# A change to a kernel

A Trainium2 kernel in raw Bass. Each change is traced through the code before it is run; then its result is given, and at the end why.

## The inputs

From the reference program:

~~~python
kernel_name = 'mk_decoder_postln_d2_seqx_r4_00c96a'
~~~

The reference program's inputs, by name, type and shape:

~~~text
x: float32 [16, 256, 256]
ctx_1024: float32 [16, 256, 256]
itok_BxSx64_0_2047: int32 [16, 256, 64]
L0_attn_W_in: float32 [256, 1024]
L0_attn_conv_w: float32 [512, 4]
L0_attn_conv_b: float32 [512]
L0_attn_W_xproj: float32 [512, 96]
L0_attn_W_dt: float32 [64, 512]
L0_attn_b_dt: float32 [512]
L0_attn_A_log: float32 [512, 16]
L0_attn_Dp: float32 [512]
L0_attn_W_out: float32 [512, 256]
L0_xattn_W_q: float32 [256, 256]
L0_xattn_W_kv_down: float32 [128, 256]
L0_xattn_W_kv_up: float32 [512, 128]
L0_xattn_W_out: float32 [256, 256]
L0_ffn_ln1_g: float32 [256]
L0_ffn_ln1_b: float32 [256]
L0_ffn_w1: float32 [1024, 256]
L0_ffn_b1: float32 [1024]
L0_ffn_ln2_g: float32 [1024]
L0_ffn_ln2_b: float32 [1024]
L0_ffn_w2: float32 [256, 1024]
L0_ffn_b2: float32 [256]
L1_attn_head_mask: float32 [16]
L1_attn_qkv_w: float32 [768, 256]
L1_attn_qkv_b: float32 [768]
L1_attn_fc_w: float32 [256, 256]
L1_attn_fc_b: float32 [256]
L1_xattn_Wq: float32 [256, 1024]
L1_xattn_Wkv: float32 [256, 2048]
L1_xattn_Wo: float32 [1024, 256]
L1_xattn_bo: float32 [256]
L1_ffn_router_w: float32 [256, 8]
L1_ffn_w_gate: float32 [8, 256, 128]
L1_ffn_w_up: float32 [8, 256, 128]
L1_ffn_w_down: float32 [8, 128, 256]
L1_ffn_ws_gate: float32 [256, 256]
L1_ffn_ws_up: float32 [256, 256]
L1_ffn_ws_down: float32 [256, 256]
~~~

## The kernel

This version passes the check below. Parts that the changes do not touch are left out, as marked.

~~~python
from contextlib import ExitStack
import numpy as np
import concourse.bass as bass
from concourse import mybir
F32 = mybir.dt.float32
BF16 = mybir.dt.bfloat16
I32 = mybir.dt.int32
ALU = mybir.AluOpType
ACT = mybir.ActivationFunctionType
AX = mybir.AxisListType.X
P = 128
B, T, D = 16, 256, 256
TT = T // P
KD = D // P
DI, NS, TAPS, RANK = 512, 16, 4, 64
# ... lines 16 to 21 left out
VW = H * 17 + 16
# ... lines 23 to 44 left out
def at(i, per, n):
    return i * per + n
def merged(first, second, order):
    ahead, turns = order
    pieces = {"x": first, "y": second}
    next(first), next(second)
    for _ in range(ahead):
        next(first)
# ... lines 53 to 80 left out
RESIDENT = [
# ... lines 82 to 87 left out
    ("wq1", (P, KD, 512), F32), ("wk1", (P, KD, 512), F32), ("wv1", (P, KD, D), F32),
# ... lines 89 to 93 left out
def build(nc, dram, out):
    ctx = ExitStack()
    with ctx:
# ... lines 97 to 100 left out
        W = {name: sb(name, shape, dt) for name, shape, dt in RESIDENT}
        first = 0
        for name, shape in COLUMNS:
            n = int(np.prod(shape))
            W[name] = W["columns"][:, first:first + n]
            if len(shape) > 1:
                W[name] = W[name].rearrange("p (a b) -> p a b", b=shape[1])
            first += n
# ... lines 109 to 128 left out
        VP0, VP1 = sb("VP0", (P, TT, VW)), sb("VP1", (P, TT, VW))
        nm0, nm1 = sb("nm0", (P, TT, P)), sb("nm1", (P, TT, P))
# ... lines 131 to 160 left out
        def in_x(start, shape, dt=F32):
# ... lines 162 to 164 left out
        xc, zs, conv = in_x(EARLY, (M, T)), in_x(EARLY + 1024, (M, T)), in_x(EARLY + 2048, (M, T))
        taps = [in_x(EARLY + 3072 + 512 * k, (2, T)) for k in range(TAPS - 1)]
        yT, csb = in_x(2048, (M, T)), in_x(EARLY + 5120, (2, T))
        bsb = in_x(1536, (2, T))
        dtr = in_x(4096, (T,))
        sp_x, sp_e, sp_l = conv, in_x(EARLY + 3072, (M, T)), in_x(EARLY + 4096, (M, T))
        sp_u = in_x(0, (M, T))
        hbuf = [in_x(3328 + 512 * s, (2, T)) for s in range(HSLOTS)]
        dt_rep = [in_x(7436 + 256 * s, (T,)) for s in range(SLOTS)]
        dtx_rep = [in_x(9484 + 256 * s, (T,)) for s in range(SLOTS)]
        oh_hi, oh_lo = in_x(4352, (P, 32), BF16), in_x(10508, (P, 16), BF16)
        cnt = in_x(6400, (P, 16), BF16)
        ix = [in_x(4608 + 128 * s, (P,)) for s in range(6)]
        ixi = [a.bitcast(I32) for a in ix]
        hib, lob = in_x(11536, (P, 2), BF16), in_x(11664, (P, 2), BF16)
        fh, qb, qT, hn = in_x(0, (TT, FF)), in_x(2048, (TT, FF), BF16), in_x(3072, (KF, T), BF16), in_x(4096, (TT, D))
        fb1, ln2g, ln2b = in_x(7436, (FF,)), in_x(8460, (FF,)), in_x(9484, (FF,))
# ... lines 182 to 189 left out
        ps = ctx.enter_context(nc.psum_tensor("ps", [P, 8, 512], F32))
        def bank(n, a=None):
            ap = ps[:, n, :]
            return ap.rearrange("p (a b) -> p a b", a=a or 2)
# ... lines 194 to 198 left out
        wide_cross, wide_moe, down_cross, down_moe = (
            sem("wide_cross"), sem("wide_moe"), sem("down_cross"), sem("down_moe"))
# ... lines 201 to 212 left out
        pads, decay_ready, dbx, h_ready, hc_ready, y_ps, y_done = (
            sem("pads"), sem("decay_ready"), sem("dbx"), sem("h_ready"), sem("hc_ready"), sem("y_ps"), sem("y_done"))
# ... lines 215 to 227 left out
        gate_ps, up_ps, w_ps, gu_silu, moe_t, moe_h = (
            sem("gate_ps"), sem("up_ps"), sem("w_ps"), sem("gu_silu"), sem("moe_t"), sem("moe_h"))
        batch_done, mask_turned = sem("batch_done"), sem("mask_turned")
        b_sb, dbx_pool = sem("b_sb"), sem("dbx_pool")
        class Attention:
            def __init__(self, tag, base, masked=False, first_pair=0, VP=None, NM=None, place=None, other_keys=0):
                self.base, self.masked, self.first_pair = base, masked, first_pair
                self.VP, self.NM = VP, NM
                if place:
                    self.QT, self.KT = place(0, (4, T)), (place(1024, (4, T)), place(other_keys, (4, T)))
                    self.PT, self.junk = place(2048, (8, TT, T)), place(2048, (8, T))
                    self.OTu = self.QT
                    self.On, self.OT = place(6144, (TT, D)), place(6656, (KD, T))
                    self.ckvT = place(7168, (T,))
                    self.rinv = sb(tag + "_rinv", (P, TT, 4, 4))
                    self.oT_ps, self.norm = sem(tag + "_oT_ps"), sem(tag + "_norm")
                    self.on_ps, self.oT = sem(tag + "_on_ps"), sem(tag + "_oT")
                else:
                    self.kevac, self.rsum = sem(tag + "_kevac"), sem(tag + "_rsum")
                    self.ln, self.shift = sem(tag + "_ln"), sem(tag + "_shift")
                if masked:
                    self.weighed = sem(tag + "_weighed")
                self.proj = sem(tag + "_proj")
                self.evac = sem(tag + "_evac")
                self.vevac = sem(tag + "_vevac")
                self.s_ps = sem(tag + "_s_ps")
                self.rmax = sem(tag + "_rmax")
                self.shift_ps = sem(tag + "_shift_ps")
                self.shifted = sem(tag + "_shifted")
                self.sT_ps = sem(tag + "_sT_ps")
                self.probs = sem(tag + "_probs")
                self.pv = sem(tag + "_pv")
                self.o = sem(tag + "_o")
            def pair_bank(self, u):
# ... lines 262 to 268 stand in the diff
        block = ctx.enter_context(nc.Block())
        @block.sync
        def _(sp):
            def store_rows(i, what, src, half):
                rows = scratch[i % 2, what][:, 512 * half:512 * half + 512]
                return sp.dma_start(rows, src[:, 2 * half:2 * half + 2].rearrange("p m t -> p (m t)"))
            def spread_rows(i, what, k, dst):
                m, e, j = k // 8, k // 4 % 2, k % 4
                first = 32 * j + 16 * e
                rows = scratch[i % 2, what][first:first + 16, T * m:T * m + T]
                return sp.dma_start(dst, rows.unsqueeze(1).to_broadcast([16, 8, T]))
            def load_x(i):
                sp.dma_start(xh[:, i % 2], dram["x"][i].rearrange("a p d -> p a d")).then_inc(x_loaded, 16)
            def load_xT(i):
                sp.dma_start(xTx[:], dram["xT"][i].rearrange("a p d -> p a d")).then_inc(xT_loaded, 16)
            def load_choices(i):
                sp.dma_start(idx[:], dram["idx"][i]).then_inc(idx_loaded, 16)
            def load_ctx(i):
                sp.dma_start(ctxT[:, i % 2], dram["ctxT"][i].rearrange("a p d -> p a d")).then_inc(ctx_loaded[i % 2], 16)
            def load_wide_cross():
                for dst, name in ((wq2, "wq2"), (wk2, "wk2"), (wv2, "wv2")):
                    sp.dma_start(dst, dram[name]).then_inc(wide_cross, 16)
            def load_wide_moe():
                for dst, name in ((wgate, "wgate"), (wup, "wup")):
                    sp.dma_start(dst, dram[name]).then_inc(wide_moe, 16)
            def first_half(i):
# ... lines 295 to 343 left out
                if i + 1 < B:
                    sp.wait_ge(digit_step, at(i, DIGIT_STEPS, DIGIT_STEPS))
                    load_choices(i + 1)
                    sp.wait_ge(att0.proj, at(i, 4, 4))
                    load_xT(i + 1)
            def second_half(i):
                yield
                if i + 2 < B:
                    sp.wait_ge(att2.proj, at(i, 12, 8))
                    load_ctx(i + 2)
                yield
                sp.wait_ge(att2.proj, at(i, 12, 12))
# ... lines 356 to 392 left out
        def _(pe):
# ... lines 394 to 402 left out
            def counted(i, first, last):
                for r in range(first, last):
# ... lines 405 to 454 left out
                              dtr[0:RANK + 2 * NS, :], start=True, stop=True)
                last.then_inc(xdbl, 1)
                yield
                for half in range(2):
                    last = mm(bank(2)[:, half, :], W["rep"][0:RANK + 2 * NS, half, :],
                              dtr[0:RANK + 2 * NS, :], start=True, stop=True)
                last.then_inc(xdbl, 1)
            def mamba(i):
                yield from counts_by_key(i)
                for n in range(UNITS // 4):
                    yield
                    if n == 0:
                        pe.wait_ge(dt_x, at(i, 2, 1))
                        if i:
                            pe.wait_ge(X.sum_read, at(i - 1, 3, 3))
                    if n == 4:
                        pe.wait_ge(y_done, at(i, 2, 1))
                    pe.wait_ge(hc_ready, at(i, UNITS, 4 * n + 4))
                    m, e = n // 2 % 2, n % 2
                    for half in range(2):
                        for j in range(4):
                            last = mm(bank(0)[32 * j:32 * j + 32, m, :], W["sely"][:, e, :],
# ... lines 477 to 485 stand in the diff
            def latent(i):
                yield
                if i == 0:
                    pe.wait_ge(w_rest, 16 * (len(RESIDENT) - FIRST))
                pe.wait_ge(ctx_loaded[i % 2], at(i // 2, 16, 16))
                for k in range(KD):
# ... lines 492 to 498 stand in the diff
                for tt in range(TT):
                    last = mm(bank(3)[:, tt, :], att0.ckvT[:, tt * P:(tt + 1) * P], W["wv0"][:], start=True, stop=True)
# ... lines 501 to 514 stand in the diff
                b0 = a.base
# ... lines 516 to 525 stand in the diff
                        for own in (True, False):
                            for j in range(2):
                                r = slice(64 * j, 64 * j + 64)
                                rows, first = (mask, 0) if own else (mask_other, 64)
                                mm(ps[:, b + j, :], W["identb"][r, first:first + P], rows[r].rearrange("p q k -> p (q k)"),
                                   start=own, stop=False)
                    for qt in range(TT):
                        for j in range(2):
                            r = slice(64 * j, 64 * j + 64)
                            last = mm(ps[:, b + j, qt * T:(qt + 1) * T], a.QT[r, t, qt * P:(qt + 1) * P], a.KT[u % 2][r, t, :],
                                      start=not a.masked, stop=not a.masked or qt == TT - 1)
                    last.then_inc(a.s_ps, 1)
                yield
                pe.wait_ge(a.rmax, at(i, 8, 8))
                for qt in range(TT):
                    last = tr(ps[:, b0, qt * P:(qt + 1) * P], a.NM[:, qt, :], W["ident"][:])
                last.then_inc(a.shift_ps, 1)
                yield
                pe.wait_ge(a.shifted, i + 1)
                ready = a.weighed if a.masked else a.probs
                def scores(n):
                    t, e = n // 4, n % 4 // 2
                    if n >= 2:
                        pe.wait_ge(a.probs, at(i, 16, n - 1))
                    for kt in range(TT):
                        for j in range(2):
                            r = slice(64 * j, 64 * j + 64)
                            last = mm(ps[:, a.sT_bank(n + j), kt * T:(kt + 1) * T], a.KT[e][r, t, kt * P:(kt + 1) * P],
                                      a.QT[r, t, :], start=True, stop=True)
# ... lines 555 to 595 left out
            def ffn(i):
# ... lines 597 to 635 left out
                for tt, b in enumerate((3, 2)):
                    yield
                    if more and tt == 0:
                        pe.wait_ge(cnt_sb, at(i + 1, 4, 2))
                    pe.wait_ge(f_q, at(i, 4, tt + 3))
                    for k in range(KF):
                        last = tr(ps[:, b, :].bitcast(BF16).rearrange("p (k t) -> p k t", t=P)[:, k, :],
                                  qb[:, tt, k * P:(k + 1) * P], W["identb"][:, 0:P])
                    last.then_inc(f_qT_ps, 1)
                for tt in range(TT):
                    yield
                    if more and tt == 0:
                        pe.wait_ge(dt_x, at(i + 1, 2, 1))
                    pe.wait_ge(f_qT, at(i, 3, tt + 2))
                    for k in range(KF):
                        last = mm(bank(0)[:, tt, :], qT[:, k, tt * P:(tt + 1) * P], w2q[:, k, :],
                                  start=(k == 0), stop=(k == KF - 1))
                last.then_inc(X.sum_ps, 1)
                if more:
                    yield from c_and_b(i + 1)
                    yield from counted(i + 1, 2, 4)
                    yield from counts_turned(i + 1)
                else:
                    yield from [None] * 4
            def self_attention(i):
                yield
# ... lines 662 to 668 stand in the diff
                            last = mm(bank(first + t // 2)[:, t % 2, :], w[:, k, t * P:(t + 1) * P], xTy[:, k, :],
                                      start=(k == 0), stop=(k == KD - 1))
                    last.then_inc(att1.proj, 1)
                yield
                pe.wait_ge(att1.vevac, at(i, 2, 1))
                for tt in range(TT):
                    for k in range(KD):
                        last = mm(bank(4)[:, tt, :], xTy[:, k, tt * P:(tt + 1) * P], W["wv1"][:, k, :],
# ... lines 677 to 683 stand in the diff
                yield
                pe.wait_ge(wide_cross, at(i, 48, 48))
                pe.wait_ge(ctx_loaded[i % 2], at(i // 2, 16, 16))
                for n, b in enumerate((5, 6, 7, 5)):
                    yield
                    if n == 3:
                        pe.wait_ge(a.kevac, at(i, 4, 1))
                    for t in (2 * n, 2 * n + 1):
                        for k in range(KD):
                            last = mm(bank(b)[:, t % 2, :], wk2[:, k, t * P:(t + 1) * P], ctxT[:, i % 2, k, :],
                                      start=(k == 0), stop=(k == KD - 1))
                    last.then_inc(a.proj, 1)
                for n, b in enumerate((6, 7, 5, 6)):
                    yield
                    if n < 3:
                        pe.wait_ge(a.kevac, at(i, 4, n + 2))
                    else:
                        pe.wait_ge(a.vevac, at(i, 4, 1))
                    for k in range(KD):
                        last = mm(ps[:, b, :], ctxT[:, i % 2, k, n // 2 * P:(n // 2 + 1) * P],
                                  wv2[:, k, n % 2 * 512:(n % 2 + 1) * 512], start=(k == 0), stop=(k == KD - 1))
                    last.then_inc(a.proj, 1)
# ... lines 706 to 726 stand in the diff
                        for g in range(2):
                            r = slice(64 * g, 64 * g + 64)
                            last = mm(ps[:, a.pair_bank(u) + g, qt * T:(qt + 1) * T], QT2[r, u, qt * P:(qt + 1) * P],
                                      KT2[r, u, :], start=True, stop=True)
                    last.then_inc(a.s_ps, 1)
                yield
                pe.wait_ge(a.shift, i + 1)
                turned_shift = ps[:, 4, 0:P].bitcast(BF16)
                for qt in range(TT):
                    last = tr(turned_shift[:, qt * P:(qt + 1) * P], shiftb[:, qt, :], W["identb"][:, 0:P])
                last.then_inc(a.shift_ps, 1)
                yield
                pe.wait_ge(a.shifted, i + 1)
                def scores(n):
                    t = n // 2
                    both = [(slice(64 * g, 64 * g + 64), a.sT_bank(n + g)) for g in range(2)]
                    if n >= 2:
                        pe.wait_ge(a.probs, at(i, 16, n - 1))
                    for r, b in both:
                        mm(bank(b), W["selx"][r, t, :], shiftT[r, :].unsqueeze(1).to_broadcast([64, TT, T]),
                           start=True, stop=False)
                    for kt in range(TT):
                        for r, b in both:
                            last = mm(ps[:, b, kt * T:(kt + 1) * T], KT2[r, t, kt * P:(kt + 1) * P], QT2[r, t, :],
                                      start=False, stop=kt == TT - 1)
                            if kt == TT - 1:
                                last.then_inc(a.sT_ps, 1)
                def times_v(t):
                    pe.wait_ge(a.probs, at(i, 16, 2 * t + 2))
                    if t >= 2 and t % 2 == 0:
                        pe.wait_ge(a.o, at(i, 4, t // 2))
                    for kt in range(TT):
                        for g in range(2):
                            n, h = 2 * t + g, 8 * g + t
                            last = mm(ps[64 * g:64 * g + 64, 4, t % 2 * T:(t % 2 + 1) * T],
                                      VV[:, kt, 64 * h:64 * h + 64], PT64[:, n % WSLOTS, kt, :],
                                      start=(kt == 0), stop=(kt == TT - 1))
                    last.then_inc(a.pv, 1)
                for n in range(0, 16, 2):
                    yield
                    scores(n)
                    if n >= 4:
                        yield
                        times_v(n // 2 - 2)
                yield
                times_v(6)
# ... lines 773 to 783 stand in the diff
            def moe(i):
                yield
                x_transposed(Y, Y.x_ready, at(i, 2, 2), at(i, 3, 3), 7, xh[:, i % 2])
                for tt in range(TT):
                    for k in range(KD):
                        last = mm(ps[:, 6, tt * E:(tt + 1) * E], xTy[:, k, tt * P:(tt + 1) * P], W["router"][:, k, :],
                                  start=(k == 0), stop=(k == KD - 1))
                last.then_inc(r_ps, 1)
                def tiles(c):
                    return (8, 9) if c == 0 else (2 * c - 2, 2 * c - 1)
                def gate_or_up(c, b, w):
                    for j, f in enumerate(tiles(c)):
                        for k in range(KD):
                            last = mm(bank(b)[:, j, :], w[:, k, f * P:(f + 1) * P], xTy[:, k, :],
                                      start=(k == 0), stop=(k == KD - 1))
                    return last
                def weights(c, b):
                    for j, e in enumerate(tiles(c)):
                        last = mm(bank(b)[:, j, :], W["selx"][:, e, :], wT[:], start=True, stop=True)
                    return last
                yield
                pe.wait_ge(wide_moe, at(i, 32, 32))
                gate_or_up(0, 4, wgate).then_inc(gate_ps, 1)
# ... lines 807 to 823 left out
                yield
                pe.wait_ge(gu_silu, at(i, 5, 2))
                gate_or_up(2, 6, wgate).then_inc(gate_ps, 1)
                yield
                pe.wait_ge(moe_t, at(i, 5, 2))
                gate_or_up(2, 7, wup).then_inc(up_ps, 1)
                weights(2, 4).then_inc(w_ps, 1)
                yield
                pe.wait_ge(moe_h, at(i, 4, 1))
                gate_or_up(3, 5, wgate).then_inc(gate_ps, 1)
                yield
                pe.wait_ge(gu_silu, at(i, 5, 3))
                gate_or_up(3, 6, wup).then_inc(up_ps, 1)
                yield
                pe.wait_ge(moe_t, at(i, 5, 3))
                weights(3, 7).then_inc(w_ps, 1)
                pe.wait_ge(moe_h, at(i, 4, 2))
                gate_or_up(4, 4, wgate).then_inc(gate_ps, 1)
                yield
                pe.wait_ge(gu_silu, at(i, 5, 4))
                gate_or_up(4, 5, wup).then_inc(up_ps, 1)
                yield
                pe.wait_ge(moe_t, at(i, 5, 4))
# ... lines 847 to 858 stand in the diff
            def all_first():
                pe.wait_ge(w_front, 16 * FRONT)
                pe.wait_ge(xT_loaded, 16)
                pe.wait_ge(setup_v, 5)
                for n in range(3):
                    projected(0, n)
                for _ in counted(0, 0, 4):
                    pass
                pe.wait_ge(cnt_sb, 4)
                projected(0, 3)
                pe.wait_ge(quant_v, 2)
                pe.wait_ge(w_first, 16 * (FIRST - FRONT))
                mm(ps[:, 4, 0:2], W["ones"][:], wscale[:, 0:2], start=True, stop=True).then_inc(setup_t, 1)
                for piece in (low_rank, c_and_b, counts_turned):
                    for _ in piece(0):
                        pass
                for i in range(B):
                    yield from mamba(i)
                    yield from latent(i)
                    yield from ffn(i)
            def all_second():
                for i in range(B):
                    yield from self_attention(i)
# ... lines 882 to 885 left out
        def _(act):
# ... lines 887 to 896 left out
            def rstd_guess_of(S, i, c, n):
# ... lines 898 to 900 left out
                f(S.rstd[:], S.lnv[:], ACT.Exp, scale=-0.5).then_inc(S.rstd_guess, 1)
            def xT_copy(S, dst, b, nth):
                act.wait_ge(S.xT_ps, nth)
                f(dst[:], bank(b), ACT.Copy).then_inc(S.xT_ready, 1)
            def count_copy(i, r):
                act.wait_ge(cnt_ps, at(i, 4, r + 1))
                f(cnt[0:32, 32 * r:32 * r + 32, :], ps[0:32, 3, :].rearrange("p (q l) -> p q l", l=16),
                  ACT.Copy).then_inc(cnt_sb, 1)
            def conv_products(i, half):
# ... lines 910 to 912 left out
                for j in range(2):
                    m = 2 * half + j
                    f(conv[:, m, :], bank(half)[:, j, :], ACT.Identity, bias=W["convb"][:, m:m + 1],
                      scale=W["convw"][:, m, TAPS - 1:TAPS])
                    for k in range(TAPS - 1):
                        late = TAPS - 1 - k
                        last = f(taps[k][:, j, late:T], bank(half)[:, j, 0:T - late], ACT.Copy,
                                 scale=W["convw"][:, m, k:k + 1])
# ... lines 921 to 929 left out
            def dt_rank(i):
                act.wait_ge(xdbl, at(i, 3, 1))
                f(dtr[0:RANK + 2 * NS, :], ps[0:RANK + 2 * NS, 0, 0:T], ACT.Copy).then_inc(dtr_sb, 1)
            def c_copy(i):
                act.wait_ge(xdbl, at(i, 3, 2))
                f(csb, bank(1), ACT.Copy).then_inc(c_sb, 1)
                act.wait_ge(xdbl, at(i, 3, 3))
                f(bsb, bank(2), ACT.Copy).then_inc(b_sb, 1)
            def softplus_parts(i, half):
# ... lines 939 to 947 left out
                f(sp_e[:, ms], sp_e[:, ms], ACT.Exp, scale=-1.0).then_inc(dt_exp, 1)
                act.wait_ge(dt_exp, at(i, 2, half + 1))
                f(sp_l[:, ms], sp_e[:, ms], ACT.Ln, bias=onec[:, 0:1]).then_inc(dt_ln, 1)
            def mamba(i, c, before):
# ... lines 952 to 954 left out
                    before.close()
                for k in range(UNITS):
                    yield
                    table(EXP_LN)
                    act.wait_ge(rep_dt[k % SLOTS], at(i, 64, 16 * (k // SLOTS + 1)))
                    if k < 2:
                        act.wait_ge(pads, at(i, 2, k + 1))
                    if k >= 2:
                        act.wait_ge(h_ready, at(i, UNITS, k - 1))
                    for half in range(2):
                        last = f(ps[:, 1 + 2 * (k % 2), half * T + 1:(half + 1) * T], dt_rep[k % SLOTS][:, 1:T], ACT.Exp,
                                 scale=aneg[:, k, half:half + 1])
                    last.then_inc(decay_ready, 1)
            def latent(i, c):
                yield
                act.wait_ge(att0.proj, at(i, 4, 1))
                f(att0.ckvT, ps[:, 3, 0:T], ACT.Copy).then_inc(att0.evac, 1)
                yield
                rstd_guess_of(X, i, c, 1)
                yield
                act.wait_ge(att0.proj, at(i, 4, 2))
                for t, b in enumerate((0, 0, 2, 2)):
# ... lines 977 to 983 stand in the diff
                yield
# ... lines 985 to 991 stand in the diff
                b0 = a.base
                def output(t):
                    act.wait_ge(a.pv, at(i, 4, t + 1))
                    f(a.OTu[:, t, :], bank(b0)[:, t % 2, :], ACT.Copy).then_inc(a.o, 1)
                for n in range(16):
                    yield
                    table(EXP_LN)
                    act.wait_ge(a.sT_ps, at(i, 16, n + 1))
                    if n >= 8 and n % 4 == 0:
                        act.wait_ge(a.pv, at(i, 4, n // 4 - 1))
                    f(a.PT[:, n % 8].rearrange("p k q -> p (k q)"), ps[:, a.sT_bank(n), :], ACT.Exp).then_inc(a.probs, 1)
                    if n >= 9 and n % 4 == 1:
                        output(n // 4 - 2)
                yield
                output(2)
                yield
                output(3)
                yield
                act.wait_ge(a.on_ps, i + 1)
                f(a.OT, bank(b0 + 3), ACT.Copy).then_inc(a.oT, 1)
            def ffn(i, c):
                more = i + 1 < B
# ... lines 1014 to 1025 left out
                f(qT[:, 0:KD, :], ps[:, 3, :].bitcast(BF16).rearrange("p (k t) -> p k t", t=T)[:, 0:KD, :],
                  ACT.Copy).then_inc(f_qT, 1)
# ... lines 1028 to 1041 left out
                yield
                if more:
                    dt_rank(i + 1)
                for half in range(2):
                    yield
                    if more:
                        softplus_parts(i + 1, half)
                    yield
                    if more:
                        count_copy(i + 1, half)
                for tt, b in enumerate((3, 2)):
                    yield
                    act.wait_ge(f_qT_ps, at(i, 3, tt + 2))
                    f(qT[:, :, tt * P:(tt + 1) * P], ps[:, b, :].bitcast(BF16).rearrange("p (k t) -> p k t", t=P),
                      ACT.Copy).then_inc(f_qT, 1)
                yield
                if more:
                    c_copy(i + 1)
                for r in (2, 3):
                    yield
                    if more:
                        count_copy(i + 1, r)
            def self_attention(i, c):
# ... lines 1065 to 1076 stand in the diff
                for n, b in enumerate((5, 6, 7, 5)):
                    yield
                    act.wait_ge(a.proj, at(i, 12, n + 1))
                    f(KT2[:, 2 * n:2 * n + 2, :], bank(b), ACT.Copy).then_inc(a.kevac, 1)
                    if n == 0:
                        yield
                        rstd_guess_of(Y, i, c, 1)
                for n, b in enumerate((6, 7, 5, 6)):
                    yield
                    act.wait_ge(a.proj, at(i, 12, n + 5))
# ... lines 1087 to 1093 stand in the diff
                def output(j):
                    act.wait_ge(a.pv, at(i, 8, 2 * j + 2))
                    f(OT2[:, 2 * j:2 * j + 2, :], bank(4), ACT.Copy).then_inc(a.o, 1)
                for u in range(8):
                    yield
                    table(EXP_LN)
                    act.wait_ge(a.rmax, at(i, 8, u + 1))
                    if u >= 2:
                        act.wait_ge(a.rsum, at(i, 8, u - 1))
                    for qt in range(TT):
                        for g in range(2):
                            last = f(junk2[:, 4 * (u % 2) + 2 * qt + g], ps[:, a.pair_bank(u) + g, qt * T:(qt + 1) * T], ACT.Exp,
                                     bias=rmax[:, qt, g, u:u + 1], accum_out=rsum[:, qt, g, u:u + 1])
                    last.then_inc(a.rsum, 1)
                yield
                table(EXP_LN)
                act.wait_ge(a.rsum, at(i, 8, 8))
                f(rsum[:], rsum[:], ACT.Ln).then_inc(a.ln, 1)
                yield
                act.wait_ge(a.shift_ps, i + 1)
                f(shiftT[:], ps[:, 4, 0:P].bitcast(BF16), ACT.Copy).then_inc(a.shifted, 1)
                for n in range(16):
                    yield
# ... lines 1117 to 1129 left out
            def moe(i, c):
# ... lines 1131 to 1138 left out
                for n, b in enumerate((4, 6, 6, 5, 4)):
# ... lines 1140 to 1145 left out
                    if n == 1:
                        yield
                        act.wait_ge(wT_ps, i + 1)
                        f(wT[:], ps[:, 4, 0:P].bitcast(BF16), ACT.Copy).then_inc(wT_sb, 1)
# ... lines 1150 to 1212 left out
        def _(v):
# ... lines 1214 to 1218 left out
            def constants():
# ... lines 1220 to 1229 left out
                for buf, value in ((VP0, 1.0), (VP1, 1.0), (nm0, 0.0), (nm1, 0.0), (shiftb, 0.0), (wsplit, 0.0)):
# ... lines 1231 to 1352 left out
            def mamba(i, c, before, dt_steps):
# ... lines 1354 to 1367 left out
                def gate(pair):
# ... lines 1369 to 1374 left out
                    tt_(yT[:, 2 * pair:2 * pair + 2, :], zs[:, 2 * pair:2 * pair + 2, :], y, ALU.mult).then_inc(y_done, 1)
# ... lines 1376 to 1394 left out
                        yield
                    if k % 4 == 3:
                        v.wait_ge(dbx_pool, at(i, UNITS // 4, k // 4 + 1))
                    else:
                        v.wait_ge(dbx, at(i, 24, k // 4 * 3 + k % 4 + 1))
                    v.wait_ge(decay_ready, at(i, UNITS, k + 1))
                    nc.vector.tensor_tensor_scan(flat(hbuf[k % HSLOTS]), ps[:, 1 + 2 * (k % 2), :], flat(hbuf[k % HSLOTS]),
                                                 0.0, ALU.mult, ALU.add).then_inc(h_ready, 1)
                    if k == 18:
                        gate(0)
                yield
                gate(1)
                for k in range(TAPS - 1):
                    nc.vector.memset(taps[k][:, :, 0:TAPS - 1 - k], 0.0)
                v.wait_ge(x_loaded, at(i, 16, 16))
                yield from residual_norm(X, i, c, 1, 1, bank(1), X.x_ready)
            def latent(i, c):
                yield from narrow_attention(i, c, att0, None)
                yield from residual_norm(X, i, c, 2, 2, bank(0), X.x_ready)
            def narrow_attention(i, c, a, copy_values):
                b0 = a.base
                at_nm = a.NM.rearrange("p q (g r) -> p g q r", r=32)
# ... lines 1417 to 1429 stand in the diff
                if a.masked:
                    for n in range(16):
                        yield
                        v.wait_ge(a.probs, at(i, 16, n + 1))
                        stt(a.PT[:, n % 8], a.PT[:, n % 8], 4.0, cntk[:], ALU.min, ALU.mult).then_inc(a.weighed, 1)
                yield
                for qt in range(TT):
                    v.wait_ge(a.oT_ps, at(i, 2, qt + 1))
                    o = ps[:, b0 + 1 + qt, :].rearrange("p (t g r) -> p t g r", g=4, r=32)
                    c.link(nc.vector.reciprocal(a.rinv[:, qt], o[:, :, :, 16]))
                    tt_(a.On[:, qt, :].rearrange("p (g t d) -> p t g d", g=4, t=4), o[:, :, :, 0:16],
                        a.rinv[:, qt].unsqueeze(3).to_broadcast([P, 4, 4, 16]), ALU.mult).then_inc(a.norm, 1)
            def ffn(i, c, next_steps):
                x = xh[:, i % 2]
                yield
                v.wait_ge(X.x_ready, at(i, 3, 2))
                yield from normalised(X, i, c, 3, x, hn, D, W["ln1g"][:], W["ln1b"][:])
                for tt in range(TT):
                    c.did(scaled(X, x, hn, tt, W["ln1g"][:], W["ln1b"][:]))
                c.settle()
                yield from quantised(i, c, hn, D, 2)
                yield
# ... lines 1452 to 1473 left out
                    yield from dt_half(next_steps, i + 1, 0)
                else:
                    yield from [None] * 2
                for r in (2, 3):
                    yield
                    if i + 1 < B:
                        one_hots(r)
                yield
                c.link(tt_(x, x, W["fb2"][:].unsqueeze(1).to_broadcast([P, TT, D]), ALU.add))
            def ffn_end(i):
                x = xh[:, i % 2]
                c = Chain(v, end_step, i, END_STEPS)
                v.wait_ge(X.sum_ps, at(i, 3, 3))
                for tt in range(TT):
                    last = stt(x[:, tt, :], bank(0)[:, tt, :], small[:, 4, tt:tt + 1], x[:, tt, :], ALU.mult, ALU.add)
                last.then_inc(X.sum_read, 1)
                v.wait_ge(X.sum_read, at(i, 3, 3))
                yield from normalised(X, i, c, 5, x, x, D)
                for tt in range(TT):
                    last = scaled(X, x, x, tt)
                last.then_inc(X.x_ready, 1)
                c.close()
# ... lines 1496 to 1502 stand in the diff
                last.then_inc(att1.vevac, 1)
                def self_values():
                    v.wait_ge(att1.proj, at(i, 3, 3))
                    for t in range(TT):
                        last = tt_(heads(VP1)[:, t], bank(4)[:, t, :].rearrange("p (h d) -> p h d", d=16),
                                   W["vb1"][:].rearrange("p (h d) -> p h d", d=16), ALU.add)
                    last.then_inc(att1.vevac, 1)
                yield from narrow_attention(i, c, att1, self_values)
                c.link(tt_(x, x, W["ob1"][:].unsqueeze(1).to_broadcast([P, TT, D]), ALU.add))
                yield from residual_norm(Y, i, c, 1, 1, bank(4), Y.x_ready)
            def cross_attention(i, c):
                a = att2
                x = xh[:, i % 2]
                for u in range(8):
                    yield
                    v.wait_ge(a.s_ps, at(i, 8, u + 1))
                    b = a.pair_bank(u)
                    nc.vector.tensor_reduce(rmax[:, :, :, u].rearrange("p q g -> p g q"),
                                            ps[:, b:b + 2, :].rearrange("p g (q k) -> p g q k", k=T),
                                            AX, ALU.max, negate=True).then_inc(a.rmax, 1)
                part = lambda n: shiftb[:].rearrange("p q (g r) -> p q g r", r=64)[:, :, :, 8 * n:8 * n + 8]
                yield
# ... lines 1525 to 1533 left out
            def moe(i, c):
# ... lines 1535 to 1565 left out
                for n in range(5):
# ... lines 1567 to 1577 left out
                    tt_(mhT[:, f0:f0 + 2, :], t1[:, n % 2], bank(ws[n]), ALU.mult).then_inc(moe_h, 1)
# ... lines 1579 to 1616 left out
def layouts(a):
# ... lines 1618 to 1670 left out
    return {
# ... lines 1672 to 1687 left out
        "wq1": tiles(heads16(qkv[:, 0].reshape(D, D).T)), "wk1": tiles(heads16(qkv[:, 1].reshape(D, D).T)),
# ... lines 1689 to 1711 left out
~~~

## The check

Each version is built for the chip and then run in the instruction-level simulator with its race detector on. The run must end, and the outputs must be finite and agree with the reference within bounds. A version can fail by a data race, a semaphore race, a deadlock, NaN or inf, wrong values, a read of memory that it has not written, or a refusal by the build. The simulator fills memory that was never written with NaN and refuses most reads of bytes that still belong to an earlier tile.

## Change 1, to the kernel above

~~~diff
--- before.py
+++ after.py
@@ -262,7 +262,7 @@
                 return self.base + 2 * ((u + self.first_pair) % 2)
             def sT_bank(self, n):
                 return self.base + 1 + n % 3
-        att0 = Attention("lat", 0, True, 0, VP0, nm0, in_x, 10508)
+        att0 = Attention("lat", 0, True, 1, VP0, nm0, in_x, 10508)
         att1 = Attention("self", 4, False, 1, VP1, nm1, in_y, 7424)
         att2 = Attention("cross", 4)
         heads = lambda vp: vp[:, :, 0:17 * H].rearrange("p t (h d) -> p t h d", d=17)[:, :, :, 0:16]
@@ -477,9 +477,10 @@
                                       hbuf[(4 * n + j) % HSLOTS][:, half, :], start=(e + half == 0), stop=(e + half == 2))
                     last.then_inc(y_ps, 1)
                 yield
-                pe.wait_ge(y_done, at(i, 2, 2))
                 for tt in range(TT):
                     for m in range(M):
+                        if tt == 0 and m == 2:
+                            pe.wait_ge(y_done, at(i, 2, 2))
                         last = mm(bank(1)[:, tt, :], yT[:, m, tt * P:(tt + 1) * P], W["wout"][:, m, :],
                                   start=(m == 0), stop=(m == M - 1))
                 last.then_inc(X.sum_ps, 1)
@@ -492,7 +493,7 @@
                     last = mm(ps[:, 3, 0:T], W["wdown0"][:, k, :], ctxT[:, i % 2, k, :], start=(k == 0), stop=(k == KD - 1))
                 last.then_inc(att0.proj, 1)
                 yield
-                pe.wait_ge(att0.evac, at(i, 3, 1))
+                pe.wait_ge(att0.evac, at(i, 5, 1))
                 for t, b in enumerate((0, 0, 2, 2)):
                     last = mm(bank(b)[:, t % 2, :], W["wk0"][:, t * P:(t + 1) * P], att0.ckvT, start=True, stop=True)
                 last.then_inc(att0.proj, 1)
@@ -501,14 +502,15 @@
                 last.then_inc(att0.proj, 1)
                 yield
                 x_transposed(X, X.x_ready, at(i, 3, 1), i + 1, 1, xh[:, i % 2])
-                pe.wait_ge(att0.evac, at(i, 3, 2))
                 for t, b in enumerate((1, 1, 0, 0)):
+                    if t == 2:
+                        pe.wait_ge(att0.evac, at(i, 5, 2))
                     for k in range(KD):
                         last = mm(bank(b)[:, t % 2, :], W["wq0"][:, k, t * P:(t + 1) * P], xTx[:, k, :],
                                   start=(k == 0), stop=(k == KD - 1))
                 last.then_inc(att0.proj, 1)
                 yield
-                pe.wait_ge(att0.evac, at(i, 3, 3))
+                pe.wait_ge(att0.evac, at(i, 5, 4))
                 pe.wait_ge(att0.vevac, at(i, 1, 1))
                 yield from narrow_attention(i, att0, W["wo0"], X)
             def narrow_attention(i, a, wo, S):
@@ -516,10 +518,14 @@
                 for u in range(8):
                     yield
                     t, b = u // 2, a.pair_bank(u)
+                    if u == 0 and not a.masked:
+                        pe.wait_ge(a.evac, at(i, 2, 2))
                     if u == 1 and not a.masked:
                         pe.wait_ge(a.vevac, at(i, 2, 2))
                     if u >= 2:
                         pe.wait_ge(a.rmax, at(i, 8, u - 1))
+                    if u == 1 and a.masked:
+                        pe.wait_ge(a.evac, at(i, 5, 5))
                     if a.masked:
                         pe.wait_ge(cnt_max, i + 1)
                         pe.wait_ge(mask_turned, at(i, 32, 32))
@@ -662,7 +668,7 @@
                 if i:
                     pe.wait_ge(Y.sum_read, at(i - 1, 3, 3))
                 x_transposed(Y, X.x_ready, at(i, 3, 3), at(i, 3, 1), 7, xh[:, i % 2])
-                for n, (first, w) in enumerate(((4, W["wq1"]), (6, W["wk1"]))):
+                for n, (first, w) in enumerate(((6, W["wk1"]), (4, W["wq1"]))):
                     yield
                     for t in range(4):
                         for k in range(KD):
@@ -677,7 +683,7 @@
                                   start=(k == 0), stop=(k == KD - 1))
                 last.then_inc(att1.proj, 1)
                 yield
-                pe.wait_ge(att1.evac, i + 1)
+                pe.wait_ge(att1.evac, at(i, 2, 1))
                 yield from narrow_attention(i, att1, W["wo1"], Y)
             def cross_attention(i):
                 a = att2
@@ -706,21 +712,21 @@
                 yield
                 pe.wait_ge(a.vevac, at(i, 4, 2))
                 x_transposed(Y, Y.x_ready, at(i, 2, 1), at(i, 3, 2), 7, xh[:, i % 2])
-                for n, b in enumerate((4, 5, 6, 4)):
+                for n, b in enumerate((4, 5, 6, 7)):
                     yield
                     if n == 1 or n == 2:
                         pe.wait_ge(a.vevac, at(i, 4, n + 2))
-                    if n == 3:
-                        pe.wait_ge(a.evac, at(i, 4, 1))
                     for t in (2 * n, 2 * n + 1):
                         for k in range(KD):
                             last = mm(bank(b)[:, t % 2, :], wq2[:, k, t * P:(t + 1) * P], xTy[:, k, :],
                                       start=(k == 0), stop=(k == KD - 1))
                     last.then_inc(a.proj, 1)
                 yield
-                pe.wait_ge(a.evac, at(i, 4, 4))
+                pe.wait_ge(a.evac, at(i, 4, 2))
                 for u in range(8):
                     yield
+                    if u == 1:
+                        pe.wait_ge(a.evac, at(i, 4, 4))
                     if u >= 2:
                         pe.wait_ge(a.rsum, at(i, 8, u - 1))
                     for qt in range(TT):
@@ -773,11 +779,13 @@
                 times_v(7)
                 yield
                 pe.wait_ge(down_cross, at(i, 16, 16))
-                pe.wait_ge(a.o, at(i, 4, 4))
+                pe.wait_ge(a.o, at(i, 4, 3))
                 for tt in range(TT):
                     if tt:
                         yield
                     for k in range(8):
+                        if tt == 0 and k == 6:
+                            pe.wait_ge(a.o, at(i, 4, 4))
                         last = mm(bank(5)[:, tt, :], OT2[:, k, tt * P:(tt + 1) * P], wo2[:, k, :],
                                   start=(k == 0), stop=(k == 7))
                 last.then_inc(Y.sum_ps, 1)
@@ -847,12 +855,13 @@
                 weights(4, 6).then_inc(w_ps, 1)
                 yield
                 pe.wait_ge(down_moe, at(i, 16, 16))
-                pe.wait_ge(moe_h, at(i, 4, 4))
                 order = (8, 9, 0, 1, 2, 3, 4, 5, 6, 7)
                 for tt in range(TT):
                     if tt:
                         yield
                     for n, f in enumerate(order):
+                        if tt == 0 and n in (0, 8):
+                            pe.wait_ge(moe_h, at(i, 4, 4 if n else 3))
                         last = mm(bank(7)[:, tt, :], mhT[:, f, tt * P:(tt + 1) * P], wmoe[:, f, :],
                                   start=(n == 0), stop=(n == KM - 1))
                 last.then_inc(Y.sum_ps, 1)
@@ -977,7 +986,8 @@
                     for e in range(2):
                         last = f(att0.KT[e][:, t, :], bank(b)[:, t % 2, :], ACT.Identity, bias=augp[:, e, t:t + 1],
                                  scale=W["pick"][:, e:e + 1])
-                last.then_inc(att0.evac, 1)
+                    if t % 2:
+                        last.then_inc(att0.evac, 1)
                 yield
                 act.wait_ge(att0.proj, at(i, 4, 3))
                 f(heads(VP0), bank(3).rearrange("p t (h d) -> p t h d", d=16), ACT.Copy).then_inc(att0.vevac, 1)
@@ -985,7 +995,7 @@
                 xT_copy(X, xTx, 1, i + 1)
                 yield
                 act.wait_ge(att0.proj, at(i, 4, 4))
-                f(att0.QT[:, 0:2, :], bank(1), ACT.Copy, scale=0.25)
+                f(att0.QT[:, 0:2, :], bank(1), ACT.Copy, scale=0.25).then_inc(att0.evac, 1)
                 f(att0.QT[:, 2:4, :], bank(0), ACT.Copy, scale=0.25).then_inc(att0.evac, 1)
                 yield from narrow_attention(i, att0)
             def narrow_attention(i, a):
@@ -1065,12 +1075,13 @@
                 yield
                 xT_copy(Y, xTy, 7, at(i, 3, 1))
                 yield
-                act.wait_ge(att1.proj, at(i, 3, 2))
+                act.wait_ge(att1.proj, at(i, 3, 1))
                 for t in range(4):
                     for e in range(2):
                         last = f(att1.KT[e][:, t, :], bank(6 + t // 2)[:, t % 2, :], ACT.Identity,
                                  bias=kbp[:, e, t:t + 1], scale=hmp[:, e, t:t + 1])
-                last.then_inc(att1.evac, 1)
+                    if t % 2:
+                        last.then_inc(att1.evac, 1)
                 yield from narrow_attention(i, att1)
             def cross_attention(i, c):
                 a = att2
@@ -1087,7 +1098,7 @@
                     f(VV[:, n // 2, n % 2 * 512:(n % 2 + 1) * 512], ps[:, b, :], ACT.Copy).then_inc(a.vevac, 1)
                 yield
                 xT_copy(Y, xTy, 7, at(i, 3, 2))
-                for n, b in enumerate((4, 5, 6, 4)):
+                for n, b in enumerate((4, 5, 6, 7)):
                     yield
                     act.wait_ge(a.proj, at(i, 12, n + 9))
                     f(QT2[:, 2 * n:2 * n + 2, :], bank(b), ACT.Copy, scale=0.125).then_inc(a.evac, 1)
@@ -1417,13 +1428,13 @@
                 for u in range(8):
                     t, b = u // 2, a.pair_bank(u)
                     yield
+                    if u == 0 and copy_values:
+                        copy_values()
                     v.wait_ge(a.s_ps, at(i, 8, u + 1))
                     last = nc.vector.tensor_reduce(at_nm[:, u % 2::2, :, 16 + t],
                                                    ps[:, b:b + 2, :].rearrange("p g (q k) -> p g q k", k=T),
                                                    AX, ALU.max, negate=True)
                     last.then_inc(a.rmax, 1)
-                    if u == 0 and copy_values:
-                        copy_values()
                 yield
                 v.wait_ge(a.shift_ps, i + 1)
                 tt_(a.QT, a.QT, ps[:, b0, 0:T].unsqueeze(1).to_broadcast([P, 4, T]), ALU.add).then_inc(a.shifted, 1)
@@ -1496,7 +1507,7 @@
             def self_attention(i, c):
                 x = xh[:, i % 2]
                 yield
-                v.wait_ge(att1.proj, at(i, 3, 1))
+                v.wait_ge(att1.proj, at(i, 3, 2))
                 for t in range(4):
                     last = ts(att1.QT[:, t, :], bank(4 + t // 2)[:, t % 2, :], hmq[:, t:t + 1], qbh[:, t:t + 1],
                               ALU.mult, ALU.add)
~~~

### Trace

1. The hunks in order.
- att0 `first_pair` 0→1, so its score pairs swap banks.
- mamba: the `y_done` 2 wait moves to tt 0, m 2 of the `wout` product (bank 1, yT).
- latent PE: `att0.evac` goes to 5 per batch. The K-bank wait moves to t 2 of the Q product, and the wait before scores becomes 4.
- narrow_attention PE: new waits at u 0 (unmasked, evac 2) and u 1 (masked, evac 5).
- self_attention PE: wk1 (banks 6, 7) comes before wq1 (banks 4, 5), and `att1.evac` becomes 2 per batch.
- cross PE: Q banks are 4, 5, 6, 7. evac 2 is awaited before u 0 and evac 4 at u 1.
- cross down: `a.o` 3, then 4 at k 6.
- moe down: `moe_h` 3, then 4 at n 8.
- ACT latent: increments after t 1 and t 3, and after each QT half.
- ACT self: waits proj 1, increments after t 1 and t 3.
- ACT cross: Q bank list changes.
- DVE: `copy_values` moves before the `s_ps` wait, and QT waits `att1.proj` 2.

2. att0 counts. ACT increments `att0.evac` at ckvT (1), t=1 (2, bank 0 drained), t=3 (3, bank 2 drained), QT[0:2] (4, bank 1 drained) and QT[2:4] (5, bank 0 drained). That makes 5 per batch. Batch 0 waits are 1, 2, 4, 5; batch 1 waits are 6, 7, 9, 10; batch 15 ends at 80. All increments come from ACT, whose queue the Trainium skill's PSUM page calls strict FIFO, so a prefix count names a fixed set of instructions.

3. Does Q overwrite undrained K? Q order is banks (1, 1, 0, 0). t 0 and 1 write bank 1, whose last content is the x transpose. They read xTx, which ACT writes from bank 1 under `xT_ready`. The body of `x_transposed`, where that wait would sit, is left out; the old code started at bank 1 too, and this hunk leaves the call alone. t 2 writes bank 0 after `att0.evac` 2, which covers both K tiles there.

4. att0 scores. `pair_bank(u)` = 2*((u+1)%2): u 0 → banks 2, 3; u 1 → 0, 1; u 2 → 2, 3; u 7 → 0, 1. Before u 0, evac 4 covers bank 2 (count 3) and vevac 1 covers bank 3 (V). The operands are QT[:, 0] (count 4) and KT[0][:, 0] (count 2). Bank 1 was drained at 4 and bank 0 at 5, and `if u == 1 and a.masked` waits for 5 before the first mask product. QT tiles 2 and 3 are first read at u 4, after that wait. Middle trip u 4: banks 2, 3 after rmax 3, whose reduce read u 2 in those banks. Last: shift turns into bank 0 after rmax 8. DVE's in-place add on QT follows `shift_ps`, hence also evac 5. Closed.

5. mamba. yT tiles 0 and 1 come from `gate(0)`, y_done 1, which PE awaited at n == 4. Tiles 2 and 3 come from gate(1), awaited at m == 2. Is bank 1 free when m 0 writes it? The scans read banks 1 (even k) and 3 (odd k), and the old wait on y_done 2 covered k 30. PE has waited `hc_ready` for all UNITS at the last n. The producer of `hc_ready` is left out; it makes the C-weighted form of hbuf that PE then reads, which requires the scan's `h_ready`. So scan 30 is behind it. gate(1) reads bank 0 while PE writes bank 1: distinct banks. The accumulation in bank 1 pauses but no other start intervenes there.

6. Self projections. K now writes 6, 7 first. Last users of those banks: moe's `weights(4, 6)` read, covered by moe_h 4 which PE waits at n 8, and the down output in bank 7, covered by `Y.sum_read`. The transposed x sits in bank 7. The wk1 product reads xTy, so it depends on the same copy that drains bank 7; the internal wait is again unseen. Cross already writes bank 4 straight after the same helper with xTy as operand.

7. Self consumers. ACT waits proj 1 = K in banks 6, 7, and KT is copied from there. DVE waits proj 2 = Q in banks 4, 5. V into bank 4 waits `att1.vevac` 1 = QT done, so both QT and bank 4 are safe. u 0 goes to banks 6, 7 and has the new `a.evac` 2; the earlier wait for 1 is subsumed. u 1 goes to banks 4, 5 after vevac 2. KT written earlier: could it land on bytes still read? wq1's product reads xTy and W["wq1"]; formerly the V product read xTy while KT was written, so xTy does not share KT's bytes, and wq1 is a separate resident tensor.

8. Deadlock question. DVE's QT copy now needs the second projection instead of the first, with one yield between on PE. The X piece that `merged` puts there cannot be placed, because its turns are left out. DVE's next Y piece already needed `s_ps` of u 0, three PE pieces later, so the streams must tolerate PE running ahead. `copy_values` moved first waits proj 3, earlier than `s_ps` 1 on PE. PE needs its vevac 2 only at u 1, so no cycle appears in the printed lines.

9. Cross. V evacuations: bank 6 (1), 7 (2), 5 (3), 6 (4). x turns in bank 7 after vevac 2. Q n 0 → bank 4, free since the self residual. n 1 → bank 5 after 3; n 2 → bank 6 after 4; n 3 → bank 7, after xTy was copied out of it. The removed wait guarded reuse of bank 4, which is no longer reused. u 0 writes 4, 5 after evac 2; u 1 writes 6, 7 after evac 4. QT2[:, 0] and [:, 1] come from evac 1; u 7 needs evac 4. ACT's bank list matches PE's.

10. Cross down. Output j fills OT2 tiles 2j and 2j+1. k 0–5 need o 3, k 6–7 need o 4. Bank 5 was last the score bank of n 15 (4+1+0); `times_v(7)` waits probs 16, so it is read. Output 3 reads bank 4 meanwhile, a different bank.

11. moe down. Four `moe_h` counts serve five chunks. `gate_or_up(4, 4, wgate)` after moe_h 2 frees bank 4 of `weights(2, 4)`, so count c means chunk c; chunk 0 (tiles 8, 9) precedes. The DVE lines that decide this are partly left out. Count 3 covers 8, 9, 0–5 and the read of bank 7 from `weights(3, 7)`. n 8, 9 are tiles 6, 7, chunk 4, count 4. Both values of the conditional match.

12. Weighing. No printed line shows a missing order. The riskiest new access is att0's u 1 write into bank 0, still being read by ACT's second QT copy; `pe.wait_ge(a.evac, at(i, 5, 5))` closes it. Next comes `wout` into bank 1, closed by `hc_ready`. Remaining doubt lies in unseen waits on `att0.evac` and in the merge order. The forecast is that the version will pass.

Verdict before the run: it passes the check (chance of passing: 85 in 100).

### Result

The version passed the check.

## Why change 1 passed

A near version failed with a data race:

~~~text
PsumBankConflict: PSUM bank conflict (core 0): PE WRITE(ps) and the earlier DVE READ(ps) both use PSUM bank 7, partitions 0-31, and nothing orders them: the earlier instruction is DVE instruction #540 and engine PE is only synchronized with DVE instructions through #538.
Prior Instruction I-29675 : DVE TensorTensor wait:S[moe_t]>=4 out=[dt.float32@region_y_set+1024:[[9216, 128], [1, 512]]] in=[dt.float32@region_y_set+4096:[[9216, 128], [1, 512]], dt.float32@ps_set+3584:[[4096, 128], [1, 512]]] op=AluOpType.mult  update:S[moe_h]++1
[cut]
~~~

From that version to this one:

~~~diff
--- before.py
+++ after.py
@@ -861,6 +861,6 @@
                         yield
                     for n, f in enumerate(order):
-                        if tt == 0 and n in (2, 8):
-                            pe.wait_ge(moe_h, at(i, 4, 3 if n == 2 else 4))
+                        if tt == 0 and n in (0, 8):
+                            pe.wait_ge(moe_h, at(i, 4, 4 if n else 3))
                         last = mm(bank(7)[:, tt, :], mhT[:, f, tt * P:(tt + 1) * P], wmoe[:, f, :],
                                   start=(n == 0), stop=(n == KM - 1))
@@ -1429,4 +1429,6 @@
                     t, b = u // 2, a.pair_bank(u)
                     yield
+                    if u == 0 and copy_values:
+                        copy_values()
                     v.wait_ge(a.s_ps, at(i, 8, u + 1))
                     last = nc.vector.tensor_reduce(at_nm[:, u % 2::2, :, 16 + t],
@@ -1434,6 +1436,4 @@
                                                    AX, ALU.max, negate=True)
                     last.then_inc(a.rmax, 1)
-                    if u == 0 and copy_values:
-                        copy_values()
                 yield
                 v.wait_ge(a.shift_ps, i + 1)
~~~

The easiest place to break is the first matmul of the moe down product. `bank(7)[:, tt, :]` is written at n 0, while `weights(3, 7)` has put a product in bank 7 that DVE still has to read. What keeps it right is `if tt == 0 and n in (0, 8):` with `pe.wait_ge(moe_h, at(i, 4, 4 if n else 3))`. At n 0 PE waits for count 3, the increment of chunk 3's multiply, which reads bank 7.

The near version had `n in (2, 8)`. Its matmuls for tiles 8 and 9 had finished operands but wrote bank 7 with no wait for that read. The message names DVE #540, `wait:S[moe_t]>=4 ... update:S[moe_h]++1`, reading `ps_set+3584`. 3584 / 512 = 7, and `moe_t` 4 is batch 0's fourth chunk, chunk 3. PE was synchronized only through #538. The PE instruction is not printed; the n 0 matmul is likely. The other differing lines, the place of `copy_values`, do not touch this pair.

The rule is the message's: a PE write and a DVE read of one bank need an order. The Trainium skill's PSUM page states the same hazard by bank and quadrant. In this product count 4 at n 8 guards only the operands, mhT tiles 6 and 7.

On a chip. No chip run of this version is shown, and a pass in the simulator leaves that open.

The trace in hindsight. The forecast was right. Step 11 decided it: "Count 3 covers 8, 9, 0–5 and the read of bank 7 from `weights(3, 7)`". The message bears this out: the multiply that waits for `moe_t` 4 reads bank 7 and increments `moe_h`. Step 12 ranked att0's bank 0 and `wout` as riskiest and did not list bank 7; a version without either of those waits is not run. Steps 3 and 6 rested on the unseen body of `x_transposed`, step 5 on the unseen producer of `hc_ready`, step 8 on the unseen turns of `merged`, and step 11 partly on unseen DVE lines. The pass settles these for the build and the simulator only.

To carry over. When a wait is moved into an accumulation loop, check both the operands of each matmul and the last read of the output's bank and quadrant: the last reader there must be ordered before the first matmul, even where that matmul's operands are ready earlier.
